# A change to a kernel

A Trainium2 kernel in raw Bass. Each change is traced through the code before it is run; then its result is given, and at the end why.

## The inputs

From the reference program:

~~~python
kernel_name = 'mk_early_fusion_d1_tok_img1024_r4_02913f'
~~~

The reference program's inputs, by name, type and shape:

~~~text
x: float32 [8, 256, 256, 3]
txt: float32 [8, 128, 256]
L0_tok_ccm: float32 [3, 3]
L0_tok_ccm_bias: float32 [3]
L0_tok_shifts: float32 [3, 16]
L0_tok_slopes: float32 [3, 16]
L0_tok_conv_w: float32 [3, 1]
L0_tok_conv_b: float32 [1]
L0_attn_W_DKV: float32 [256, 64]
L0_attn_W_UK: float32 [64, 256]
L0_attn_W_UV: float32 [64, 256]
L0_attn_W_UQ: float32 [256, 256]
L0_attn_W_O: float32 [256, 256]
L0_ffn_router_w: float32 [256, 8]
L0_ffn_w1: float32 [8, 256, 1024]
L0_ffn_w2: float32 [8, 1024, 256]
L0_ffn_bias: float32 [1, 1, 256]
~~~

## The kernel

This version passes the check below. Parts that the changes do not touch are left out, as marked.

~~~python
from contextlib import ExitStack
import numpy as np
import concourse.bass as bass
from concourse import mybir
F32 = mybir.dt.float32
F32R = mybir.dt.float32r
BF16 = mybir.dt.bfloat16
I32 = mybir.dt.int32
U32 = mybir.dt.uint32
ALU = mybir.AluOpType
ACT = mybir.ActivationFunctionType
AX_X = mybir.AxisListType.X
P = 128
B = 8
NT = 3
T = NT * P
DIM = 256
KC = DIM // P
LAT = 64
HEADS = 16
HD = DIM // HEADS
HALF = HEADS // 2
CH = 3
PTS = 16
# ... lines 25 to 33 left out
SCALE = 1.0 / np.sqrt(HD)
MASKED = -1.0e30
Q_PARTS = (0, 0, 0, 1, 1, 2)
K_PARTS = (0, 1, 2, 0, 1, 0)
# ... lines 38 to 44 stand in the diff
TOKENS = B * T
OUT_ROWS = TOKENS + P
ROW = DIM + 4
# ... lines 48 to 50 left out
NPRM = 9 + 3 + 48 + 48 + 3 + 1 + DIM
MAT_UK = KC * P + KC * DIM
MAT_WO = MAT_UK + 2 * DIM
NMAT = MAT_WO + KC * DIM + KC * E
# ... lines 55 to 61 stand in the diff
            return (where or ctx).enter_context(nc.sbuf_tensor(name, shape, dt))
        banks = [ctx.enter_context(nc.psum_tensor(f"bank{i}", [P, 512], F32)) for i in range(2)]
        s_bank = ctx.enter_context(nc.psum_tensor("s_bank", [P, 3, 512], F32))
        t_bank = ctx.enter_context(nc.psum_tensor("t_bank", [P, 3, 512], F32))
        ident = sb("ident", [P, P])
        wr = [sb(f"wr{i}", [P, NW]) for i in range(2)]
        w_in = [ctx.enter_context(nc.semaphore(f"w_in{i}")) for i in range(2)]
        sent = [ctx.enter_context(nc.semaphore(f"sent{q}")) for q in range(2)]
        sent_last = ctx.enter_context(nc.semaphore("sent_last"))
# ... lines 71 to 79 stand in the diff
    W = DIM
    KE = TOPK * E
    NG = 2
    FIRST, LAST = -1, 2 * B + 4
    def live(b):
        return 0 <= b < B
    def turn_live(n):
        return 0 <= n < 2 * B
    def late(b):
        return 2 <= b < B
    with ExitStack() as own:
        def buf(name, shape, dt=F32):
            return sb(name, shape, dt, own)
        def sem(name):
            return own.enter_context(nc.semaphore(name))
        hid = buf("hid", [P, B, NT, DIM])
# ... lines 96 to 99 left out
        eps_t = buf("eps_t", [P, NT])
# ... lines 101 to 103 left out
        prm = buf("prm", [P, NPRM])
        bias = prm[:, NPRM - DIM:NPRM]
        ccm_t = prm[:, 0:9]
        cbias = prm[:, 9:12]
        shift_t = prm[:, 12:60]
        slope_t = prm[:, 60:108]
        conv_t = prm[:, 108:111]
# ... lines 111 to 116 stand in the diff
        uk = mat[:, MAT_UK:MAT_UK + DIM]
        uv = mat[:, MAT_UK + DIM:MAT_WO]
        wo = mat[:, MAT_WO:MAT_WO + KC * DIM].rearrange("p (c n) -> p c n", c=KC)
        rw = mat[:, MAT_WO + KC * DIM:NMAT].rearrange("p (c e) -> p c e", c=KC)
        xin = [wr[q][:, 0:CH * IT * W].rearrange("p (c j w) -> p c j w", j=IT, c=CH) for q in range(2)]
# ... lines 122 to 131 left out
        part = [[buf(f"part{k}{i}", [P, T], BF16) for i in range(3)] for k in range(4)]
        qs = [[buf(f"qs{q}{h}", [SROWS, HALF, T], BF16) for h in range(2)] for q in range(2)]
        ks = [[buf(f"ks{q}{h}", [SROWS, HALF, T], BF16) for h in range(2)] for q in range(2)]
# ... lines 135 to 155 left out
        row = [buf(f"row{q}", [P, NT, ROW]) for q in range(2)]
# ... lines 157 to 168 left out
        seen = buf("seen", [P, NT + 1, KE], BF16)
# ... lines 170 to 175 left out
        slot_i = [buf(f"slot_i{q}", [P, NT, TOPK], I32) for q in range(2)]
        consts = sem("consts")
# ... lines 178 to 184 stand in the diff
        rest_in = sem("rest_in")
        text_in = [sem(f"text_in{i}") for i in range(2)]
        x_in = [sem(f"x_in{q}") for q in range(2)]
# ... lines 188 to 190 left out
        shifts_made = sem("shifts_made")
        g_base = sem("g_base")
        g_step = sem("g_step")
        relu_done = sem("relu_done")
        acc_step = sem("acc_step")
        more_step = sem("more_step")
        passed = sem("passed")
# ... lines 198 to 200 left out
        ve_done = sem("ve_done")
        rstd_done = sem("rstd_done")
# ... lines 203 to 207 left out
        qk_ps = sem("qk_ps")
        part_sb = sem("part_sb")
# ... lines 210 to 216 stand in the diff
        m_part = sem("m_part")
        mT_ps = sem("mT_ps")
        mT_sb = sem("mT_sb")
        m_in = [sem(f"m_in{i}") for i in range(NG)]
        t_ready = sem("t_ready")
# ... lines 222 to 246 left out
        res_last = sem("res_last")
        C = banks[1]
# ... lines 249 to 259 stand in the diff
            return C[:, T:T + NT * KE] if b < B - 2 else s_bank[:, 1, 0:NT * KE]
        def project_bank(b, k):
            return s_bank[:, 2, :] if b == B - 1 and k else M[0]
        def rows_bank(b, c):
# ... lines 264 to 271 stand in the diff
            return M[key] if key in (0, 1) else (s_bank if key[0] == "s" else t_bank)[:, int(key[1]), :]
        def qk_step(b, k, stage):
            return 12 * b + (EARLY_ORDER[b].index((k, stage)) if b < EARLY else 3 * k + stage) + 1
        def part_made(b, k, stage):
            if b == 0:
                mine = [(kk, i) for kk, i in EARLY_ORDER[0] if kk % 2 == k % 2]
                return (part_dve if k % 2 else part_sb), mine.index((k, stage)) + 1
# ... lines 279 to 284 stand in the diff
            def load_x(b):
# ... lines 286 to 310 stand in the diff
                    sp.dma_start(out[TOKENS:OUT_ROWS, :], empty[:, 0, 0:DIM]).then_inc(zeroed, 16)
                share = SLOTS // P // PIECES
                flat = slot_rows.rearrange("(a p) d -> p a d", p=P)
                sp.dma_start(flat[:, i * share:(i + 1) * share, :],
                             empty[:, :, :].to_broadcast([P, share, ROW])).then_inc(zeroed, 16)
            def store(b):
                if b < B - 1:
                    sp.wait_ge(res_done, b + 1)
                else:
# ... lines 320 to 343 stand in the diff
                        store(b - 2)
                    if b + 2 == B:
                        sp.wait_ge(tok_done, B)
                        for i, w in enumerate(weight_layouts(w1, w2, 0)):
# ... lines 348 to 365 stand in the diff
        @block.gpsimd
        def _(pool):
            pool.memset(ident[:, :], 0.0).then_inc(consts, 1)
            pool.memset(eps_t[:, :], EPS).then_inc(consts, 1)
            pool.memset(neg_half[:, :], -0.5).then_inc(consts, 1)
            pool.wait_ge(consts, 3)
            pool.affine_select(out=ident[:, :], in_=ident[:, :], compare_op=ALU.not_equal, fill=1.0, base=0,
                               pattern=[[-1, P]], channel_multiplier=1).then_inc(consts, 1)
            pool.wait_ge(consts, 4)
            pool.tensor_copy(ident_b[:, :], ident[:, :]).then_inc(consts, 1)
# ... lines 376 to 380 left out
                               pattern=[[-1, P]], channel_multiplier=1).then_inc(masks, 1)
            pool.affine_select(out=mask_q[:, :], in_=mask_q[:, :], compare_op=ALU.is_ge, fill=MASKED, base=0,
# ... lines 383 to 388 stand in the diff
            pool.tensor_copy(empty[:, 0, DIM:DIM + 1].bitcast(I32), token[:, TILES:TILES + 1]).then_inc(empty_made, 1)
            pool.wait_ge(empty_made, 3)
# ... lines 391 to 399 stand in the diff
                pool.wait_ge(ve_done, b + 1)
                pool.tensor_tensor(rstd[:, :], ve[:, :], neg_half[:, :], ALU.pow).then_inc(rstd_done, 1)
            def rstds2(b):
                pool.wait_ge(var2_done, NT * b + NT)
                pool.tensor_tensor(ve2[:, :], mv2[:, :, 1], eps_t[:, :], ALU.add).then_inc(ve2_done, 1)
# ... lines 405 to 411 left out
            def send(b):
                q = b % 2
                pool.wait_ge(slot_done, b + 1)
                for k in range(TOPK):
                    for t in range(NT):
                        pool.indirect_dma_start(
                            out=slot_rows, out_offset=bass.IndirectOffsetOnAxis(ap=slot_i[q][:, t, k:k + 1], axis=0),
# ... lines 419 to 424 stand in the diff
            pool.iota(iota_i[:, :, :], pattern=[[0, TOPK], [1, E]], base=0,
                      channel_multiplier=0).then_inc(routes_ready, 1)
            pool.iota(base_i[:, :, :], pattern=[[E * CAP, TOPK], [CAP, E]], base=0,
                      channel_multiplier=0).then_inc(routes_ready, 1)
            for q in range(2):
                pool.memset(row[q][:, :, DIM + 1 + TOPK:ROW], 0.0).then_inc(routes_ready, 1)
            pool.wait_ge(routes_ready, 7)
            pool.affine_select(out=tri[:, :], in_=tri[:, :], compare_op=ALU.is_gt, fill=0.0, base=0,
# ... lines 433 to 438 stand in the diff
                if n % 2 == 0:
                    if live(b + 2):
                        rstds(b + 2)
                else:
                    if live(b - 1):
                        rstds2(b - 1)
                    if b == 2:
                        pool.wait_ge(zeroed, 16 * (PIECES + 1))
                    if live(b - 2):
                        send(b - 2)
                    if b == 1:
                        pool.wait_ge(prm_in, 16)
# ... lines 451 to 453 left out
        def _(pe):
            last = {}
            def scores(n, p, grp):
                b, half = n // 2, n % 2
                m = 4 * n + p
                if p == 0 and grp == 0:
                    pe.wait_ge(stack_in[half], 16 * NL * (b + 1))
                if m == 0 and grp == 0:
                    for i in range(3):
                        release(f"s{i}")
                if m:
                    pe.wait_ge(s_read, 2 * (m - 1) + grp + 1)
                q, k = qs[b % 2][half], ks[b % 2][half]
                for i in range(2):
                    h = 2 * p + i
                    for j in BANK_TILES[grp]:
                        dst, w = s_region(s_bank, j, i)
# ... lines 471 to 473 left out
            def shifted_scores(n, p, unit):
                b, half = n // 2, n % 2
                at = 3 * (4 * n + p) + unit
                if p % 2 == 0 and unit == 0:
# ... lines 478 to 485 stand in the diff
                    pe.wait_ge(exp_done, at - 1)
                q, k = qs[b % 2][half], ks[b % 2][half]
                bank = t_bank[:, at % 2, :]
                for h, j, col in (((2 * p, 0, 0), (2 * p, 2, T)), ((2 * p, 1, 0), (2 * p + 1, 1, 2 * P)),
                                  ((2 * p + 1, 0, 0), (2 * p + 1, 2, T)))[unit]:
# ... lines 491 to 493 left out
                mm.then_inc(t_ready, 1)
# ... lines 495 to 510 left out
            def values(n, grp):
                G = NG * n + grp
                b, half = n // 2, n % 2
# ... lines 514 to 517 left out
                for j in range(NT):
                    for i in range(GH):
                        src = pt[:, 2 * grp + i // 2, i % 2, :]
# ... lines 521 to 539 left out
            def project(b, k):
                pe.wait_ge(cn_sb, 2 * b + 2)
                take("last" if b == B - 1 and k else 0, hid_add, 2 * b + k + 1)
                dst = project_bank(b, k)
# ... lines 544 to 548 left out
            def tokens_back(b, c, bank):
                pe.wait_ge(xn_done, NT * b + NT)
                take(bank, xnT_sb, KC * b + c + 1 if b else KC)
                for t in range(NT):
                    mm = pe.transpose(M[bank][:, t * P:(t + 1) * P], xn[:, t, c * P:(c + 1) * P], ident[:, :])
                mm.then_inc(xnT_ps, 1)
            def latents(b, bank):
                pe.wait_ge(xnT_sb, KC * b + KC)
                take(bank, ckv_sb, b + 1)
                for c in range(KC):
                    mm = pe.matmul(bank_of(bank)[:, 0:T], dkv[:, c, :], xnT[:, c, :], start=(c == 0), stop=(c == KC - 1))
                mm.then_inc(ckv_ps, 1)
            def query_key(b, k, stage):
                half, s = k // 2, k % 2
                cols = slice(half * P, (half + 1) * P)
                dst = bank_of(part_key(b, k))[:, 0:T]
                if stage == 0:
                    pe.wait_ge(xnT_sb, KC * b + KC)
                    if s:
                        pe.wait_ge(ckv_sb, b + 1)
                    take(part_key(b, k), *part_made(b, k, 2))
                    if s == 0:
                        for c in range(KC):
                            mm = pe.matmul(dst, uq[:, c, cols], xnT[:, c, :], start=(c == 0), stop=(c == KC - 1))
                    else:
                        mm = pe.matmul(dst, uk[:, cols], ckvT[:, :], start=True, stop=True)
                else:
                    pe.wait_ge(*part_made(b, k, stage - 1))
                    mm = pe.matmul(dst, minus_b[:, :], part[k][stage - 1][:, :], start=False, stop=True,
                                   skip_group_check=True)
                mm.then_inc(qk_ps, 1)
# ... lines 580 to 593 left out
            def router(b):
                pe.wait_ge(rowT_sb, KC * b + KC)
                take(route_key(b), step, ROUTER_STEPS * b + 1)
                dst = logit_bank(b)
# ... lines 598 to 602 left out
            def ranks(b):
# ... lines 604 to 607 left out
                for t in range(NT):
                    dst = rank_bank(b)[:, t * KE:(t + 1) * KE]
                    pe.matmul(dst, tri[:, :], ohb[:, t, :], start=True, stop=False)
                    mm = pe.matmul(dst, ones[:, :], seen[:, t, :], start=False, stop=True)
                mm.then_inc(rank_ps, 1)
            def turning(count):
                for _ in range(count):
# ... lines 615 to 622 stand in the diff
            pe.wait_ge(prepared, 1)
            latents(0, "C")
            for k, stage in EARLY_ORDER[0]:
# ... lines 626 to 634 stand in the diff
                nxt, cur, prev = turn_live(n + 1), turn_live(n), turn_live(n - 1)
                for p in range(4):
# ... lines 637 to 642 left out
                    if p == 1:
                        routed = not odd and live(b - 2)
# ... lines 645 to 652 left out
                    if p == 3:
                        routed = not odd and live(b - 2) and n != OVER
                        if routed:
                            ranks(b - 2)
                        if cur:
                            contexts_back(n, 0, routed)
                    if odd and p == 0 and late(b + 2):
                        tokens_back(b + 2, 1, 1)
                    if odd and p and late(b + 2):
# ... lines 662 to 671 stand in the diff
                        query_key(b + 1, 3, 2)
                    if p == 0 and prev:
                        values(n - 1, 1)
# ... lines 675 to 682 stand in the diff
                            rows_back(b - 1, 0)
# ... lines 684 to 694 left out
                    if odd:
                        if p == 2 and prev:
# ... lines 697 to 705 stand in the diff
                        if p == 1 and live(b + 1):
# ... lines 707 to 713 left out
                        if n == LAST - 2 and p == 1:
                            turning(40)
                        if n == LAST - 2 and p == 3:
                            turning(220)
                        if p == 3 and live(b + 2):
# ... lines 719 to 728 stand in the diff
                    act.wait_ge(pv_done, NG * (n - 1) + p // 2 + 1)
                act.wait_ge(t_ready, at + 1)
                bank = t_bank[:, at % 2, :]
# ... lines 732 to 736 left out
            def maxima(n, grp):
# ... lines 738 to 740 left out
                act.activation(mT[:, grp, :], M_b[0:MPARTS * GH, 0:T], ACT.Copy).then_inc(mT_sb, 1)
# ... lines 742 to 746 left out
            def contexts(n, grp):
# ... lines 748 to 751 left out
                act.activation(cx[:, grp, :], C[:, 0:T], ACT.Copy).then_inc(cx_sb, 1)
            def contexts_out(n, bank):
# ... lines 754 to 756 left out
                act.activation(cn[:, n % 2, :], M[bank][:, 0:T], ACT.Copy).then_inc(cn_sb, 1)
            def colours(b, d):
                if d == 0:
                    act.wait_ge(prm_in, 16)
                    act.wait_ge(x_in[b % 2], 16 * (b // 2 + 1))
                    if b:
                        act.wait_ge(tok_done, b)
                act.activation(g[:, d, :, :], xin[b % 2][:, 0, :, :], ACT.Identity, bias=cbias[:, d:d + 1],
                               scale=ccm_t[:, d:d + 1]).then_inc(g_base, 1)
            def relus(b, c):
                if b == 0:
                    act.wait_ge(shifts_made, 1)
                act.wait_ge(g_step, 6 * b + 4 + c)
                if b:
                    act.wait_ge(tok_done, b)
                act.activation(r[:, c, :, :], g[:, c, :, :], ACT.Relu, bias=minus_s[:, c:c + 1]).then_inc(relu_done, 1)
            def tokens_back(b, c, bank):
                act.wait_ge(xnT_ps, KC * b + c + 1)
                act.activation(xnT[:, c, :], M[bank][:, 0:T], ACT.Copy).then_inc(xnT_sb, 1)
            def latents(b, bank):
                act.wait_ge(ckv_ps, b + 1)
                act.activation(ckvT[:, :], bank_of(bank)[:, 0:T], ACT.Copy).then_inc(ckv_sb, 1)
# ... lines 779 to 785 stand in the diff
                act.wait_ge(v_ps, 2 * b + i + 1)
# ... lines 787 to 789 left out
                src = M[bank][:, 0:(2 - i) * DIM].rearrange("p (t h d) -> p t h d", h=HEADS, d=HD)
                act.activation(vb[b % 2][:, tiles, :, 0:HD], src, ACT.Copy).then_inc(v_sb, 1)
            def rows_back(b, c):
                act.wait_ge(rowT_ps, KC * b + c + 1)
                act.activation(rowT[:, c, :], rows_bank(b, c)[:, 0:T], ACT.Copy).then_inc(rowT_sb, 1)
# ... lines 795 to 797 left out
            for d in range(CH):
                colours(0, d)
            for c in range(CH):
                relus(0, c)
            for d in range(CH):
# ... lines 803 to 817 stand in the diff
                for p in range(4):
                    if p == 3 and prev:
                        contexts_out(n - 1, 0 if odd else 1)
                    if odd and p and late(b + 2):
# ... lines 822 to 830 left out
                    if odd and p == 0 and late(b + 2):
                        tokens_back(b + 2, 1, 1)
                    if odd and p and late(b + 2):
# ... lines 834 to 839 stand in the diff
                        exps(n, p, 1)
# ... lines 841 to 844 left out
                    if odd and p and late(b + 2):
# ... lines 846 to 853 stand in the diff
                        relus(b + 2, 2)
                    if not odd and p == 2 and live(b - 2):
# ... lines 856 to 862 left out
                    if not odd and p == 0 and live(b + 2):
                        relus(b + 2, 0)
# ... lines 865 to 873 stand in the diff
                        rows_back(b - 1, 1)
                    if not odd and p == 3 and live(b + 2):
                        tokens_back(b + 2, 0, 1)
        @block.vector
        def _(dve):
# ... lines 879 to 904 left out
            def normalise(n, grp):
# ... lines 906 to 908 left out
                src = C[:, 0:T].rearrange("p (j h c) -> p j h c", j=NT, h=GH)[:, :, :, 0:HD]
                dst = cxn[n % 2][:, :, grp * GH * HD:(grp + 1) * GH * HD].rearrange("p j (h c) -> p j h c", c=HD)
                by = rs[:, grp, :, :].rearrange("p j (h o) -> p j h o", o=1).to_broadcast([P, NT, GH, HD])
                dve.tensor_tensor(dst, src, by, ALU.mult).then_inc(cxn_done, 1)
            def residual(b, k):
                dve.wait_ge(wo_ps, 2 * b + k + 1)
                tiles = slice(0, 2) if k == 0 else slice(2, 3)
                src = project_bank(b, k)[:, 0:(2 - k) * DIM].rearrange("p (t d) -> p t d", d=DIM)
                dve.tensor_tensor(hid[:, b, tiles, :], hid[:, b, tiles, :], src, ALU.add).then_inc(hid_add, 1)
            def colours(b, i):
                c, d = 1 + i // CH, i % CH
                if c == 1:
                    dve.wait_ge(g_base, CH * b + d + 1)
                else:
                    dve.wait_ge(g_step, 6 * b + d + 1)
# ... lines 924 to 931 stand in the diff
                                          ALU.mult, ALU.add).then_inc(acc_step, 1)
                    else:
                        dve.wait_ge(acc_step, CH * b + c)
                        dve.scalar_tensor_tensor(out=acc, in0=r[:, c, :, :],
                                                 scalar=curve_w[:, c * PTS:c * PTS + 1], in1=acc,
                                                 op0=ALU.mult, op1=ALU.add).then_inc(acc_step, 1)
            def curve_rest(b):
                dve.wait_ge(acc_step, CH * b + CH)
                dve.sem_inc(passed, 1)
                with dve.If(more_points):
                    with dve.Fori(1, PTS) as i:
# ... lines 943 to 946 left out
                        for c in range(CH):
                            dve.wait_ge(more_step, done + CH + c)
                            dve.scalar_tensor_tensor(out=acc, in0=r[:, c, :, :],
                                                     scalar=curve_w[:, bass.ds(c * PTS + i, 1)], in1=acc,
                                                     op0=ALU.mult, op1=ALU.add).then_inc(more_step, 1)
                        dve.wait_ge(more_step, done + 2 * CH)
                        dve.sem_inc(passed, 1)
                dve.tensor_scalar(hid[:, b, 0:IT, :], acc, 0.0, 1.0, ALU.max, ALU.min).then_inc(tok_done, 1)
            def norms(b):
                if b < 2:
                    dve.wait_ge(text_in[b], 16)
                dve.bn_stats(stats[:, NT - 1, :], hid[:, b, NT - 1, :]).then_inc(ln_step, 1)
                dve.wait_ge(tok_done, b + 1)
                for t in range(IT):
                    dve.bn_stats(stats[:, t, :], hid[:, b, t, :]).then_inc(ln_step, 1)
# ... lines 962 to 967 left out
            def scaled(b):
                dve.wait_ge(rstd_done, b + 1)
                if b:
                    dve.wait_ge(xnT_ps, KC * b)
                for t in range(NT):
                    dve.tensor_scalar(xn[:, t, :], hid[:, b, t, :], mv[:, t, 0:1], rstd[:, t:t + 1],
                                      ALU.subtract, ALU.mult).then_inc(xn_done, 1)
            def norms2(b):
                dve.wait_ge(hid_add, 2 * b + 2)
                for t in range(NT):
                    dve.bn_stats(stats2[:, t, :], hid[:, b, t, :]).then_inc(ln2_step, 1)
# ... lines 979 to 1049 left out
            def tokens_back(b, c, bank):
                dve.wait_ge(xnT_ps, KC * b + c + 1)
                dve.tensor_copy(xnT[:, c, :], M[bank][:, 0:T]).then_inc(xnT_sb, 1)
            def keys(b, k, stage):
                dve.wait_ge(qk_ps, qk_step(b, k, stage))
                dve.tensor_copy(part[k][stage][:, :], bank_of(part_key(b, k))[:, 0:T]).then_inc(part_dve, 1)
            def last_residual(b):
                dve.wait_ge(row_done, (NT + 1) * b + NT + 1)
# ... lines 1058 to 1094 stand in the diff
            scaled(1)
            for n in range(FIRST, LAST):
                b, odd = n // 2, n % 2
# ... lines 1098 to 1173 left out
def experts(nc, common, wr, w_in, routed, w1, w2, slot_rows, out):
# ... lines 1175 to 1177 left out
    NX = 4
    with ExitStack() as own:
        def buf(name, shape, dt=F32):
            return sb(name, shape, dt, own)
        def sem(name):
            return own.enter_context(nc.semaphore(name))
# ... lines 1184 to 1194 left out
        x_in = [sem(f"e_x_in{i}") for i in range(NX)]
# ... lines 1196 to 1210 left out
        PIECE = 256
        PIECES = [slice(at, at + PIECE) for at in range(0, NW, PIECE)]
# ... lines 1213 to 1287 left out
        def _(act):
            def rows(u):
# ... lines 1290 to 1293 left out
            def hidden(u, f):
                at = steps(u) + f
# ... lines 1296 to 1329 left out
        def _(dve):
            def rows(u):
# ... lines 1332 to 1334 left out
            def hidden(u, f):
                at = steps(u) + f
# ... lines 1337 to 1355 left out
        def _(pe):
            def transpose_rows(u):
                rows = xr[u % NX]
# ... lines 1359 to 1365 left out
            def hidden(u, f):
# ... lines 1367 to 1374 left out
                parts = [(w, xx, c) for c in range(KC) for w, xx in ((w1h, xh[k]), (w1h, xl[k]), (w1l, xh[k]))]
# ... lines 1376 to 1379 left out
            def result(u, f):
# ... lines 1381 to 1385 left out
                for t in range(CT):
                    rows = slice(t * P, (t + 1) * P)
# ... lines 1388 to 1406 left out
def laid_out(inputs):
    def by_rows(a, cols=None):
        a = np.asarray(a)
        rows = KC * P
        wide = np.zeros((rows, cols or a.shape[1]), a.dtype)
        wide[:a.shape[0], :a.shape[1]] = a
        return wide.reshape(KC, P, -1).transpose(1, 0, 2).reshape(P, -1)
    def of(name):
# ... lines 1415 to 1423 stand in the diff
    import concourse.bacc as _bacc
    from concourse.bass_utils import run_bass_kernel_spmd as _run
    nc = _bacc.Bacc("TRN2", target_bir_lowering=False, num_devices=1)
    arrays, args = {}, []
    for name, data in laid_out(inputs).items():
# ... lines 1429 to 1434 left out
~~~

## The check

Each version is built for the chip and then run in the instruction-level simulator with its race detector on. The run must end, and the outputs must be finite and agree with the reference within bounds. A version can fail by a data race, a semaphore race, a deadlock, NaN or inf, wrong values, a read of memory that it has not written, or a refusal by the build. The simulator fills memory that was never written with NaN and refuses most reads of bytes that still belong to an earlier tile.

## Change 1, to the kernel above

~~~diff
--- before.py
+++ after.py
@@ -38,7 +38,6 @@
 MROW = len(Q_PARTS) * HD
 MPARTS = 2
 SROWS = MROW + MPARTS
-PROWS = 3 * HD
 GH = 4
 BANK_TILES = ((0, 2), (1,))
 NW = KC * FFN
@@ -55,7 +54,6 @@
 def rows_to_all(ap, n):
     return bass.AP(tensor=ap.tensor, offset=ap.offset, ap=[[0, P], [1, n]])
 def build(nc, x, txt, params, mats, w1, w2, out):
-    qk_scratch = nc.dram_tensor("qk_scratch", [B, 2, 2, PROWS, HALF, T], BF16, kind="Internal").ap()
     slot_rows = nc.dram_tensor("slot_rows", [SLOTS, ROW], F32, kind="Internal").ap()
     with ExitStack() as ctx:
         def sb(name, shape, dt=F32, where=None):
@@ -71,9 +69,9 @@
         res_out = ctx.enter_context(nc.semaphore("res_out"))
         common = (ident, banks, s_bank, t_bank, sb)
         routed = (sent, sent_last, res_out)
-        front(nc, common, wr, w_in, routed, x, txt, params, mats, w1, w2, qk_scratch, slot_rows, out)
+        front(nc, common, wr, w_in, routed, x, txt, params, mats, w1, w2, slot_rows, out)
         experts(nc, common, wr, w_in, routed, w1, w2, slot_rows, out)
-def front(nc, common, wr, w_in, routed, x, txt, params, mats, w1, w2, qk_scratch, slot_rows, out):
+def front(nc, common, wr, w_in, routed, x, txt, params, mats, w1, w2, slot_rows, out):
     ident, banks, s_bank, t_bank, sb = common
     sent, sent_last, res_out = routed
     IT = NT - 1
@@ -111,6 +109,7 @@
         convb_t = prm[:, 111:112]
         curve_w = buf("curve_w", [P, CH * PTS])
         minus_s = buf("minus_s", [P, CH])
+        warm = buf("warm", [P, NT])
         mat = buf("mat", [P, NMAT])
         dkv = mat[:, 0:KC * P].rearrange("p (c n) -> p c n", c=KC)
         uq = mat[:, KC * P:KC * P + KC * DIM].rearrange("p (c n) -> p c n", c=KC)
@@ -178,7 +177,8 @@
         masks = sem("masks")
         ones_made = sem("ones_made")
         minus_made = sem("minus_made")
-        stack_ready = sem("stack_ready")
+        curve_made = sem("curve_made")
+        warm_made = sem("warm_made")
         routes_ready = sem("routes_ready")
         prm_in = sem("prm_in")
         mats_in = sem("mats_in")
@@ -210,7 +210,6 @@
         part_dve = sem("part_dve")
         v_ps = sem("v_ps")
         v_sb = sem("v_sb")
-        spilled = [sem(f"spilled{h}") for h in range(2)]
         stack_in = [sem(f"stack_in{h}") for h in range(2)]
         s_ready = sem("s_ready")
         s_read = sem("s_read")
@@ -249,11 +248,9 @@
         OVER = 2 * B
         M = [banks[0], t_bank[:, 2, :]]
         M_b = banks[0][:, :].bitcast(BF16)
-        Q_RUNS = ((0, 0, 1, 3), (3, 1, 1, 2), (5, 2, 1, 1))
-        K_RUNS = ((0, 0, 3, 1), (3, 0, 2, 1), (5, 0, 1, 1))
-        NL = len(Q_RUNS) + len(K_RUNS)
+        NL = len(Q_PARTS) + len(K_PARTS)
         AT = (0, T + P, T)
-        PIECES = 6
+        PIECES = 4
         def logit_bank(b):
             return C[:, T:T + NT * E] if b < B - 2 else s_bank[:, 0, 0:NT * E]
         def rank_bank(b):
@@ -264,8 +261,8 @@
             return M[1] if b == B - 1 and c else M[0]
         EARLY = 2
         EARLY_ORDER = (((0, 0), (1, 0), (2, 0), (0, 1), (1, 1), (3, 0), (0, 2), (1, 2), (2, 1), (3, 1), (2, 2), (3, 2)),
-                       tuple((k, i) for i in range(3) for k in range(4)))
-        EARLY_BANKS = (("s0", "s1", "s2", "t0"), (1, "C", "t0", "t1"))
+                       tuple((k, i) for half in ((0, 1), (2, 3)) for i in range(3) for k in half))
+        EARLY_BANKS = (("s0", "s1", "s2", "t0"), (1, "C", 1, "C"))
         def bank_of(key):
             if key == "C":
                 return C
@@ -279,6 +276,15 @@
             return part_sb, qk_step(b, k, stage) - 6
         def part_key(b, k):
             return EARLY_BANKS[b][k] if b < EARLY else 1
+        def stack(queue, b, k, stage):
+            half, s = k // 2, k % 2
+            dst = (ks if s else qs)[b % 2][half]
+            queue.wait_ge(*part_made(b, k, stage))
+            if b >= 2 and stage == 0:
+                queue.wait_ge(t_ready, 12 * (2 * (b - 2) + half + 1))
+            for at, piece in enumerate(K_PARTS if s else Q_PARTS):
+                if piece == stage:
+                    queue.dma_start(dst[at * HD:(at + 1) * HD], part[k][stage][:, :]).then_inc(stack_in[half], 16)
         block = own.enter_context(nc.Block())
         @block.sync
         def _(sp):
@@ -286,25 +292,6 @@
                 if b >= 2:
                     sp.wait_ge(g_step, 6 * (b - 2) + 6)
                 sp.dma_start(xin[b % 2].rearrange("p c j w -> p (c j w)"), x[b]).then_inc(x_in[b % 2], 16)
-            def spill(b, k, stages=range(3)):
-                half, s = k // 2, k % 2
-                for i in stages:
-                    sp.wait_ge(*part_made(b, k, i))
-                    rows = qk_scratch[b, half, s, i * HD:(i + 1) * HD]
-                    sp.dma_start(rows.rearrange("d h t -> h d t"), part[k][i][:, :]).then_inc(spilled[half], 16)
-            def load_stack(b, half):
-                sp.wait_ge(spilled[half], 16 * 6 * (b + 1))
-                if b >= 2:
-                    sp.wait_ge(t_ready, 12 * (2 * (b - 2) + half + 1))
-                for s, dst, runs in ((0, qs[b % 2][half], Q_RUNS), (1, ks[b % 2][half], K_RUNS)):
-                    scratch = qk_scratch[b, half, s]
-                    for at, piece, parts, times in runs:
-                        src = scratch[piece * HD:(piece + 1) * HD].rearrange("r h t -> r (h t)")
-                        row, row_el = list(src.ap[0]), list(src.ap[1])
-                        again = [HD * row[0] if parts > 1 else 0, parts * times]
-                        src = bass.AP(tensor=src.tensor, offset=src.offset, ap=[row, again, row_el])
-                        to = dst[at * HD:(at + parts * times) * HD].rearrange("r h t -> r (h t)")
-                        sp.dma_start(to, src).then_inc(stack_in[half], 16)
             def empty_rows(i):
                 if i == 0:
                     sp.wait_ge(empty_made, 3)
@@ -320,24 +307,28 @@
                     sp.wait_ge(res_last, 1)
                 sp.dma_start(out[b * T:(b + 1) * T, :].rearrange("(t p) d -> p t d", p=P),
                              hid[:, b, :, :]).then_inc(res_out, 16)
-            sp.dma_start(prm[:, :], rows_to_all(params, NPRM)).then_inc(prm_in, 16)
+            load_x(0)
+            sp.wait_ge(x_in[0], 16)
             sp.dma_start(mat[:, 0:MAT_WO], mats[:, 0:MAT_WO]).then_inc(mats_in, 16)
+            load_x(1)
             sp.dma_start(mat[:, MAT_WO:NMAT], mats[:, MAT_WO:NMAT]).then_inc(rest_in, 16)
+            sp.dma_start(hid[:, 1:B, NT - 1, :], txt[1:B].rearrange("b p d -> p b d")).then_inc(text_in[1], 16)
             load_x(2)
-            for i in range(2):
-                empty_rows(i)
-            for half in range(2):
-                for i in range(3):
-                    spill(0, 2 * half, (i,))
-                    spill(0, 2 * half + 1, (i,))
-                load_stack(0, half)
+            for i in range(3):
+                stack(sp, 0, 0, i)
+            for i in range(3):
+                for k in (2, 3):
+                    stack(sp, 0, k, i)
             for n in range(FIRST, LAST):
                 b = n // 2
                 if n % 2 == 0:
-                    if live(b + 1):
-                        load_stack(b + 1, 0)
-                    if live(b + 1) and b + 1 >= EARLY:
-                        spill(b + 1, 3)
+                    if b + 1 == 1:
+                        for i in range(3):
+                            for k in (2, 3):
+                                stack(sp, 1, k, i)
+                    elif live(b + 1):
+                        for i in range(3):
+                            stack(sp, b + 1, 3, i)
                     if live(b + 2) and live(b + 4):
                         load_x(b + 4)
                     if live(b - 2):
@@ -348,18 +339,17 @@
                             sp.dma_start(wr[i][:, :].rearrange("p (c f) -> p c f", f=w.shape[2]),
                                          w).then_inc(w_in[i], 16)
                 else:
-                    if live(b + 1) and b + 1:
-                        load_stack(b + 1, 1)
                     if b + 2 == 1:
                         for i in range(3):
-                            for k in range(4):
-                                spill(1, k, (i,))
+                            for k in (0, 1):
+                                stack(sp, 1, k, i)
                         load_x(3)
                     elif live(b + 2):
                         for k in range(3):
-                            spill(b + 2, k)
-                if 2 <= n + 3 < PIECES:
-                    empty_rows(n + 3)
+                            for i in range(3):
+                                stack(sp, b + 2, k, i)
+                if 0 <= n < PIECES:
+                    empty_rows(n)
             for i in range(2):
                 sp.wait_ge(w_in[i], 16)
             sp.wait_ge(zeroed, 16 * (PIECES + 1))
@@ -383,6 +373,12 @@
                                pattern=[[-1, P]], channel_multiplier=1).then_inc(masks, 1)
             pool.affine_select(out=mask_k[:, :], in_=mask_k[:, :], compare_op=ALU.is_ge, fill=MASKED, base=0,
                                pattern=[[1, P]], channel_multiplier=-1).then_inc(masks, 1)
+            pool.wait_ge(prm_in, 16)
+            pool.tensor_scalar(minus_s[:, :], shift_t.rearrange("p (c n) -> p c n", c=CH)[:, :, 0], -1.0, None,
+                               ALU.mult).then_inc(shifts_made, 1)
+            for c in range(CH):
+                pool.tensor_scalar(curve_w[:, c * PTS:(c + 1) * PTS], slope_t[:, c * PTS:(c + 1) * PTS],
+                                   conv_t[:, c:c + 1], None, ALU.mult).then_inc(curve_made, 1)
             pool.memset(empty[:, :, :], 0.0).then_inc(empty_made, 1)
             pool.iota(token[:, :], pattern=[[P, TILES + 1]], base=0, channel_multiplier=1).then_inc(empty_made, 1)
             pool.wait_ge(empty_made, 2)
@@ -391,9 +387,8 @@
             for q in range(2):
                 pool.memset(vb[q][:, :, :, HD:2 * HD], 1.0).then_inc(ones_made, 1)
             pool.wait_ge(ones_made, 2)
-            for q, h in ((0, 0), (0, 1), (1, 1)):
-                pool.memset(ks[q][h][MROW:SROWS, :, :], -1.0).then_inc(minus_made, 1)
-            pool.wait_ge(minus_made, 3)
+            pool.memset(ks[0][0][MROW:SROWS, :, :], -1.0).then_inc(minus_made, 1)
+            pool.wait_ge(minus_made, 1)
             def rstds(b):
                 pool.wait_ge(var_done, NT * b + NT)
                 pool.tensor_tensor(ve[:, :], mv[:, :, 1], eps_t[:, :], ALU.add).then_inc(ve_done, 1)
@@ -419,6 +414,9 @@
                             in_=row[q][:, t, :], in_offset=None, bounds_check=SLOTS - 1,
                             oob_is_err=False).then_inc(sent_last if b == B - 1 and k else sent[q], 16)
             rstds(0)
+            for q, h in ((0, 1), (1, 0), (1, 1)):
+                pool.memset(ks[q][h][MROW:SROWS, :, :], -1.0).then_inc(minus_made, 1)
+            pool.wait_ge(minus_made, 4)
             pool.memset(tri[:, :], 1.0).then_inc(routes_ready, 1)
             pool.memset(ones[:, :], 1.0).then_inc(routes_ready, 1)
             pool.memset(seen[:, :, :], 0.0).then_inc(routes_ready, 1)
@@ -433,6 +431,8 @@
                                pattern=[[1, P]], channel_multiplier=-1).then_inc(routes_ready, 1)
             pool.tensor_copy(iota_e[:, :, :], iota_i[:, :, :]).then_inc(routes_ready, 1)
             pool.tensor_copy(base[:, :, :], base_i[:, :, :]).then_inc(routes_ready, 1)
+            for i in range(3):
+                stack(pool, 0, 1, i)
             rstds(1)
             for n in range(FIRST, LAST):
                 b = n // 2
@@ -478,8 +478,7 @@
                     pe.wait_ge(m_in[p // 2], 16 * MPARTS * (n + 1))
                     if n == 0 and p == 0:
                         pe.wait_ge(ones_made, 2)
-                        pe.wait_ge(minus_made, 3)
-                        pe.wait_ge(stack_ready, 1)
+                        pe.wait_ge(minus_made, 4)
                 if at < 2:
                     release(f"t{at}")
                 else:
@@ -615,8 +614,8 @@
                     pe.matmul(t_bank[:, 1, 0:P], ident_b[:, :], ident_b[:, :], start=True, stop=True)
             pe.wait_ge(consts, 5)
             pe.wait_ge(masks, 6)
-            pe.wait_ge(relu_done, 1)
-            turning(60)
+            pe.wait_ge(relu_done, CH)
+            turning(56)
             for c in range(KC):
                 tokens_back(0, c, c)
             pe.wait_ge(mats_in, 16)
@@ -626,9 +625,7 @@
                 query_key(0, k, stage)
             for i in range(2):
                 token_values(0, i, i)
-            turning(40)
-            for c in range(KC):
-                tokens_back(1, c, c)
+            turning(24)
             pe.wait_ge(rest_in, 16)
             for n in range(FIRST, LAST):
                 b, odd = n // 2, n % 2
@@ -662,10 +659,19 @@
                         query_key(b + 2, p - 1, 1)
                     if not odd and p == 0 and late(b + 1):
                         query_key(b + 1, 3, 1)
+                    if n == FIRST and p == 3:
+                        for k in (0, 1):
+                            query_key(1, k, 1)
+                    if n == 0 and p < 2:
+                        for k in (2, 3):
+                            query_key(1, k, 2 * p)
                     if cur:
                         shifted_scores(n, p, 1)
                     if nxt:
                         scores(n + 1, p, 1)
+                    if n == 0 and p == 0:
+                        for k in (2, 3):
+                            query_key(1, k, 1)
                     if odd and p and late(b + 2):
                         query_key(b + 2, p - 1, 2)
                     if not odd and p == 0 and late(b + 1):
@@ -675,8 +681,8 @@
                     if p == 2 and cur:
                         values(n, 0)
                     if odd:
-                        if p == 0 and live(b + 2):
-                            latents(b + 2, 1 if late(b + 2) else 0)
+                        if p == 0 and late(b + 2):
+                            latents(b + 2, 1)
                         if p == 0 and live(b - 1) and n < OVER:
                             project(b - 1, 1)
                         if p == 3 and live(b - 1):
@@ -697,9 +703,14 @@
                             contexts_out(n - 1, 0)
                         if late(b + 2):
                             query_key(b + 2, p, 0)
-                        if b + 2 == 1 and p:
-                            for k in range(4):
-                                query_key(1, k, p - 1)
+                        if n == FIRST and p == 0:
+                            for c in range(KC):
+                                tokens_back(1, c, c)
+                        if n == FIRST and p == 1:
+                            latents(1, 0)
+                        if n == FIRST and p >= 2:
+                            for k in (0, 1):
+                                query_key(1, k, 2 * (p - 2))
                         if p == 3 and live(b - 1):
                             rows_back(b - 1, 1)
                     else:
@@ -719,10 +730,10 @@
                             tokens_back(b + 2, 0, 1)
         @block.scalar
         def _(act):
-            act.dma_start(xin[0].rearrange("p c j w -> p (c j w)"), x[0]).then_inc(x_in[0], 16)
+            act.dma_start(prm[:, :], rows_to_all(params, NPRM)).then_inc(prm_in, 16)
             act.dma_start(hid[:, 0, NT - 1, :], txt[0]).then_inc(text_in[0], 16)
-            act.dma_start(xin[1].rearrange("p c j w -> p (c j w)"), x[1]).then_inc(x_in[1], 16)
-            act.dma_start(hid[:, 1:B, NT - 1, :], txt[1:B].rearrange("b p d -> p b d")).then_inc(text_in[1], 16)
+            act.wait_ge(consts, 3)
+            act.activation(warm[:, :], eps_t[:, :], ACT.Identity).then_inc(warm_made, 1)
             def exps(n, p, unit):
                 at = 3 * (4 * n + p) + unit
                 if unit == 0 and p % 2 == 0 and n:
@@ -779,7 +790,7 @@
             def query_key(b, k, stage):
                 act.wait_ge(qk_ps, qk_step(b, k, stage))
                 if b:
-                    act.wait_ge(spilled[k // 2], 16 * 6 * b)
+                    act.wait_ge(stack_in[k // 2], 16 * NL * b)
                 act.activation(part[k][stage][:, :], bank_of(part_key(b, k))[:, 0:T],
                                ACT.Copy).then_inc(part_sb, 1)
             def token_values(b, i, bank):
@@ -803,15 +814,17 @@
                 colours(1, d)
             tokens_back(0, 0, 0)
             latents(0, "C")
-            for k, stage in EARLY_ORDER[0]:
-                if k % 2 == 0:
-                    query_key(0, k, stage)
+            relus(1, 0)
+            query_key(0, 0, 0)
+            relus(1, 1)
+            query_key(0, 2, 0)
+            query_key(0, 0, 1)
+            relus(1, 2)
+            query_key(0, 0, 2)
+            query_key(0, 2, 1)
+            query_key(0, 2, 2)
             for i in range(2):
                 token_values(0, i, i)
-            for c in range(CH):
-                relus(1, c)
-            for c in range(KC):
-                tokens_back(1, c, c)
             for n in range(FIRST, LAST):
                 b, odd = n // 2, n % 2
                 nxt, cur, prev = turn_live(n + 1), turn_live(n), turn_live(n - 1)
@@ -834,6 +847,12 @@
                         query_key(b + 2, p - 1, 1)
                     if not odd and p == 0 and late(b + 1):
                         query_key(b + 1, 3, 1)
+                    if n == FIRST and p == 3:
+                        for k in (0, 1):
+                            query_key(1, k, 1)
+                    if n == 0 and p < 2:
+                        for k in (2, 3):
+                            query_key(1, k, 2 * p)
                     if not odd and p == 1 and live(b + 2):
                         relus(b + 2, 1)
                     if cur:
@@ -846,8 +865,11 @@
                         query_key(b + 2, p - 1, 2)
                     if not odd and p == 0 and late(b + 1):
                         query_key(b + 1, 3, 2)
-                    if odd and p == 0 and live(b + 2):
-                        latents(b + 2, 1 if late(b + 2) else 0)
+                    if odd and p == 0 and late(b + 2):
+                        latents(b + 2, 1)
+                    if n == 0 and p == 0:
+                        for k in (2, 3):
+                            query_key(1, k, 1)
                     if odd and p == 3 and live(b - 1):
                         rows_back(b - 1, 0)
                     if not odd and p == 1 and live(b + 2):
@@ -865,9 +887,14 @@
                     if not odd and p == 1 and live(b + 1):
                         token_values(b + 1, 0, 0)
                         token_values(b + 1, 1, 1)
-                    if b + 2 == 1 and odd and p:
-                        for k in range(4):
-                            query_key(1, k, p - 1)
+                    if n == FIRST and p == 0:
+                        for c in range(KC):
+                            tokens_back(1, c, c)
+                    if n == FIRST and p == 1:
+                        latents(1, 0)
+                    if n == FIRST and p >= 2:
+                        for k in (0, 1):
+                            query_key(1, k, 2 * (p - 2))
                     if odd and p and live(b + 3):
                         colours(b + 3, p - 1)
                     if odd and p == 3 and live(b - 1):
@@ -924,8 +951,8 @@
                 dve.scalar_tensor_tensor(out=g[:, d, :, :], in0=xin[b % 2][:, c, :, :],
                                          scalar=ccm_t[:, c * CH + d:c * CH + d + 1], in1=g[:, d, :, :],
                                          op0=ALU.mult, op1=ALU.add).then_inc(g_step, 1)
-            def curve(b):
-                for c in range(CH):
+            def curve(b, channels=range(CH)):
+                for c in channels:
                     dve.wait_ge(relu_done, CH * b + c + 1)
                     if c == 0:
                         dve.tensor_scalar(acc, r[:, 0, :, :], curve_w[:, 0:1], convb_t[:, 0:1],
@@ -1058,37 +1085,35 @@
                 dve.tensor_tensor(hid[:, b, :, :], hid[:, b, :, :],
                                   bias.rearrange("p (o d) -> p o d", o=1).to_broadcast([P, NT, DIM]),
                                   ALU.add).then_inc(res_last, 1)
-            dve.memset(ks[1][0][MROW:SROWS, :, :], -1.0).then_inc(stack_ready, 1)
             dve.wait_ge(prm_in, 16)
-            for c in range(CH):
-                dve.tensor_scalar(curve_w[:, c * PTS:(c + 1) * PTS], slope_t[:, c * PTS:(c + 1) * PTS],
-                                  conv_t[:, c:c + 1], None, ALU.mult).then_inc(passed, 1)
             dve.tensor_reduce(flag_f[:, 0:1], slope_t[0:1, :].rearrange("p (c n) -> p c n", c=CH)[:, :, 1:PTS],
                               mybir.AxisListType.XY, ALU.max, apply_absolute_value=True).then_inc(passed, 1)
-            dve.wait_ge(passed, CH + 1)
+            dve.wait_ge(passed, 1)
             dve.tensor_scalar(flag_i[:, :], flag_f[:, 0:1], 0.0, None, ALU.not_equal).then_inc(passed, 1)
-            dve.wait_ge(passed, CH + 2)
+            dve.wait_ge(passed, 2)
             more_points = dve.value_load(flag_i[0:1, 0:1], min_val=0, max_val=1)
-            dve.tensor_scalar(minus_s[:, :], shift_t.rearrange("p (c n) -> p c n", c=CH)[:, :, 0], -1.0, None,
-                              ALU.mult).then_inc(shifts_made, 1)
             for i in range(6):
                 colours(0, i)
             dve.wait_ge(mats_in, 16)
             dve.tensor_scalar(uq, uq, float(SCALE), None, ALU.mult).then_inc(prepared, 1)
+            dve.wait_ge(curve_made, CH)
             curve(0)
             curve_rest(0)
             norms(0)
             variances(0)
-            colours(1, 0)
             scaled(0)
             tokens_back(0, 1, 1)
-            for i, (k, stage) in enumerate(kk for kk in EARLY_ORDER[0] if kk[0] % 2):
-                if i < 3:
-                    colours(1, i + 1)
-                keys(0, k, stage)
-            for i in range(4, 6):
+            for i in range(6):
                 colours(1, i)
-            curve(1)
+            keys(0, 1, 0)
+            curve(1, (0,))
+            keys(0, 1, 1)
+            curve(1, (1,))
+            keys(0, 3, 0)
+            keys(0, 1, 2)
+            curve(1, (2,))
+            keys(0, 3, 1)
+            keys(0, 3, 2)
             curve_rest(1)
             norms(1)
             variances(1)
@@ -1415,9 +1440,11 @@
         return np.asarray(inputs[f"L0_{name}"])
     x = np.asarray(inputs["x"]).reshape(B, NT - 1, P, DIM, CH).transpose(0, 2, 4, 1, 3).reshape(B, P, -1)
     params = np.concatenate([of(f"tok_{n}").ravel() for n in _TOK] + [of("ffn_bias").ravel()])
+    def by_depth(a):
+        return a.reshape(-1, 2, HALF, HD).transpose(0, 1, 3, 2).reshape(-1, DIM)
     up = np.zeros((P, 2 * DIM), x.dtype)
-    up[:LAT] = np.concatenate([of("attn_W_UK"), of("attn_W_UV")], axis=1)
-    mats = np.concatenate([by_rows(of("attn_W_DKV"), P), by_rows(of("attn_W_UQ")), up, by_rows(of("attn_W_O")),
+    up[:LAT] = np.concatenate([by_depth(of("attn_W_UK")), of("attn_W_UV")], axis=1)
+    mats = np.concatenate([by_rows(of("attn_W_DKV"), P), by_rows(by_depth(of("attn_W_UQ"))), up, by_rows(of("attn_W_O")),
                            by_rows(of("ffn_router_w"))], axis=1)
     return {"x": x, "txt": inputs["txt"], "params": params, "mats": mats, "w1": of("ffn_w1"), "w2": of("ffn_w2")}
 def kernel(**inputs):
~~~

### Trace

1. The hunks in order.
- `PROWS`, `qk_scratch` and its argument go.
- New buffer `warm`; `stack_ready` goes, `curve_made` and `warm_made` come; `spilled` goes.
- `NL` goes from 3+3=6 to 6+6=12; `PIECES` from 6 to 4.
- `EARLY_ORDER[1]` runs k=0,1, then k=2,3; `EARLY_BANKS[1]` becomes `(1, "C", 1, "C")`.
- New `stack`: SBUF-to-SBUF DMAs from `part[k][stage]` into `qs`/`ks`, counted on `stack_in[half]`; `spill` and `load_stack` go.
- SP prologue and loop reordered; `empty_rows(n)` for n=0..3.
- Pool takes `minus_s`, `curve_w`, all four `ks` memsets and `stack(pool, 0, 1, i)`.
- PE waits `minus_made` 4 and `relu_done` CH; the work of b=1 moves into n=-1 and n=0.
- ACT loads `prm`, writes `warm`, waits on `stack_in`, interleaves `relus(1, c)`.
- DVE splits `curve(1)`, waits `curve_made`, renumbers `passed`.
- Host: `by_depth` permutes columns of W_UQ and W_UK.

2. Layout of `stack`. HD=16, HALF=8. The destination `dst[at*HD:(at+1)*HD]` is [16, 8, 384]; the source is [128, 384]; both hold 49152 bf16 elements. `by_depth` makes column half·128+d·8+h, so source partition d·8+h meets destination (d, h) in flat order. For `by_rows(by_depth(W_UQ))` the columns stay 256. Partitions come from dim 0 on both sides and no cast occurs, so SP and Pool may both issue it. Whether the builder accepts such unequal shapes between two SBUF tensors is not in the printed lines.

3. Count on `stack_in[half]`. Q_PARTS gives 3, 2, 1 DMAs for stages 0, 1, 2; K_PARTS gives 3, 2, 1. That is 12 DMAs, 192 per b, and PE waits 192·(b+1): 192, 384, … 1536. Can a DMA of b+1 fill the count of b? Each `stack` of b+1 waits `part_made(b+1, …)`, whose ACT copy first waits `stack_in[k // 2]` ≥ 192·(b+1). No increment of b+1 exists before that value is full. The same ACT wait frees `part[k][stage]` for rewriting.

4. Overwrite of `qs`/`ks[b % 2]`. Stage 0 waits `t_ready` ≥ 12·(2(b-2)+half+1): b=2 half 0 gives 12, b=2 half 1 gives 24, b=7 half 1 gives 144. Stages 1 and 2 follow on SP, which issues only after that wait.

5. Does that `t_ready` wait stall the loop? At n=1 SP runs `stack(2, 2, 0)` with `t_ready` 24, the end of turn 1. ACT's `query_key(2, 2, ·)` needs only `stack_in[1]` ≥ 384, issued at n=0. PE's `scores(3, …)` needs 576 on half 1 in turn 2; k=2 is issued at the end of turn 1, and `stack(2, 3, i)` at n=2 depends on PE work at p=0 of that turn. Where `scores(n+1, 0, 0)` stands within p=0 decides the matter.

6. `scores(n + 1, p, 1)` is printed before `query_key(b + 1, 3, 2)`, and group 0 of the same p precedes group 1, since `s_read` counts 2(m-1)+grp+1. So at n=2, p=0, `scores(3, 0, 0)` comes before `query_key(2, 3, 2)`. It waits `stack_in[half]` for n=3: b=1, half 1, value 384. Step 5 misread the turn: turn 3 is b=1, and b=2 half 1 is turn 5, scored at n=4. PE does not need the value 576 until n=4, after k=3 of b=2 at n=2. This closes for late b.

7. The same for b=1. n=-1: `scores(0)` needs half 0 ≥ 192 (SP k=0, Pool k=1). n=0: `scores(1)` needs half 1 ≥ 192, from the SP prologue. n=1: half 0 ≥ 384, issued at n=-1. n=2: half 1 ≥ 384, issued at n=0. All precede their use.

8. PE against ACT at n=0, p=0. PE: (2,0), (3,0), `shifted_scores(0,0,1)`, `scores(1,0,1)`, (2,1), (3,1). ACT: (2,0), (3,0), `exps(0,0,1)`, then (2,1), (3,1). `qk_step(1, …)` runs 13..24 in order (0,0),(1,0),(0,1),(1,1),(0,2),(1,2),(2,0)…(3,2). PE issues stage 0 at n=-1 p=2 late, stage 1 at p=3 early, stage `2*(p-2)`=2 at p=3 late, then k=2,3 at n=0: p=0 stage 0, stage 1, p=1 stage 2. The order agrees on both engines, and `part_sb` = step−6 holds, with six ACT copies for b=0.

9. Banks 1 and C for b=1. `take` and `release` are left out; by their arguments `take` records the reader's semaphore for the next user. Bank 1 holds k=2's group from n=0 p=0 to p=1 early. `token_values(1, 1, 1)` comes late in p=1 on both engines, after (2,2). `tokens_back(2, 0, 1)` comes at p=3. C is next written by `values(0, 0)` at p=2; its body is left out. On ACT the copy (3,2) at p=1 precedes `exps(0,1,1)`, one of the exps that `values` reads. `router` and `ranks` start at b=2. The other banks' `start=True` matmuls leave these groups' bits alone.

10. Prologue of b=1. DVE `colours(1, i)` needs `g_base` 4..6, which ACT issues after `tok_done` 1. `relus(1,0)` waits `g_step` 10, met before `keys(0,1,0)`; DVE's `tokens_back(0,1,1)` precedes it, so ACT's `latents(0)` passes. `curve(1,(0,))` waits `relu_done` 4; `keys(0,1,1)` needs step 5, which needs ACT (0,0), after `relus(1,0)`. `curve(1,(2,))` needs `relus(1,2)`, after ACT (0,1), step 4. No cycle forms. The `keys` order (1,0),(1,1),(3,0),(1,2),(3,1),(3,2) equals `mine`, as does ACT's (0,0),(2,0),(0,1),(0,2),(2,1),(2,2).

11. SP order. `load_x(2)` waits `g_step` 6, which of the loads needs only `prm` and x[0]. `norms(1)` waits `text_in[1]`, issued earlier. `load_x(3)` waits `g_step` 12. Pool's `stack(pool,0,1,i)` waits `part_dve` 1, 2, 4, needing `rstds(0)`, which precedes it; `rstds(1)` follows and `var_done` does not depend on it.

12. Memsets of `ks` rows 96..97: three now follow `rstds(0)`; PE waits 4 before the first shifted score. `stack` writes rows 0..95 only. The reading rows of `scores` are left out. PE reaches `scores` only after Pool's `stack` DMAs, issued behind `pool.wait_ge(minus_made, 4)`.

13. `passed`. The prologue added 3+1+1=5 increments before the change and adds 2 now. `curve_rest` does `sem_inc(passed, 1)`, and lines 943 to 946, inside `If(more_points)`, are left out. These lines are not in the diff, so they cannot be traced. Each prologue increment is awaited (1, then 2) before the next.

14. New operands and constants. Pool's `tensor_scalar` works in SBUF after `prm_in` 16; ACT waits `shifts_made`, DVE `curve_made` 3. `warm` reads `eps_t` after `consts` 3; Pool waits 3 itself before the fourth increment. `PIECES`=4: `zeroed` reaches 16·5=80 with four pieces plus the `out` rows; `share` depends on SLOTS, left out. `empty_rows` now precede Pool's wait at b=2.

15. Weighing. No printed line shows a fault. The riskiest new access is the `stack` DMA over `qs`/`ks` and the rewrite of `part`, closed by the `t_ready` wait and `act.wait_ge(stack_in[k // 2], 16 * NL * b)`. Open risks lie in unprinted parts: acceptance of the unequal DMA shapes between two SBUF tensors, any wait on `passed`, and the hand-over of C. The version should pass.

Verdict before the run: it passes the check (chance of passing: 66 in 100).

### Result

The version failed with a data race.

~~~text
RaceCondition: Serialization hazard (Pool instruction with Q7 core 6 writing SBUF partitions 96-111 then Pool instruction with Q7 core 0 writing SBUF partitions 96-111): the earlier instruction is Pool instruction #28 and engine Pool is only synchronized with Pool instructions through #27 when the current instruction issues; two Q7 cores both reading, or both writing, the same 16 SBUF partitions at the same time can corrupt data and hang the Pool engine (seen on trn2 hardware). Make the Pool engine wait for the earlier instruction's completion before it issues the current one.
Earlier instruction:
I-443 :  PL TensorTensor wait:S[ve_done]>=1 out=[dt.float32@rstd_set:[[3, 128], [1, 3]]] in=[dt.float32@ve_set:[[3, 128], [1, 3]], dt.float32@neg_half_set:[[3, 128], [1, 3]]] op=AluOpType.pow  update:S[rstd_done]++1
Current instruction:
I-444 :  PL Memset out=[dt.bfloat16@ks01_set+294912:[[3072, 2], [1, 3072]]] mode=Const constant=49024  update:S[minus_made]++1
~~~

## Trying a fix

Pool's `rstds(0)` ends with the `ALU.pow` that writes `rstd`: start partition 0, 128 partitions. Q7 cores are counted from the operand's start partition, so core 6 writes 96-111. The next Pool instruction, the memset of `ks[0][1][MROW:SROWS]`, starts at partition 96 with two rows, so its core 0 serves the same group. Inside `rstds`, Pool waits for `ve_done`, but not for the pow's `rstd_done`; hence #27 is covered and #28 is not. The change set this off by placing `for q, h in ((0, 1), (1, 0), (1, 1))` directly behind `rstds(0)`. Pool must wait for the pow before that loop, which keeps the new order. The first memset stands behind `ones_made`, and `minus_made` 4 covers the later full-width writes.

~~~diff
--- before.py
+++ after.py
@@ -415,4 +415,5 @@
                             oob_is_err=False).then_inc(sent_last if b == B - 1 and k else sent[q], 16)
             rstds(0)
+            pool.wait_ge(rstd_done, 1)
             for q, h in ((0, 1), (1, 0), (1, 1)):
                 pool.memset(ks[q][h][MROW:SROWS, :, :], -1.0).then_inc(minus_made, 1)
~~~

The pow of `rstds(0)` is the first to raise `rstd_done`, so a wait for 1 orders its completion before all three memsets. The pow needs nothing that comes after the wait, so no cycle forms, and `rstds(1)` raises the count only later in Pool's own order. The memsets use one core and are awaited. The remaining risk is a second fault in the new DMAs or in the bank hand-over through left-out lines. Chance of passing: 77 in 100.

The patched version stopped with an error in the simulator.

~~~text
RuntimeError: Attempt to update semaphore #145 stack_in0 in software dma but it must start at 0 and instead its value is 64
~~~

### A second try, on top of the first

The serialization hazard is gone; the run now shows a second fault that it hid. A semaphore must be 0 at its first software-DMA update. The Trainium skill's DMA page makes DMAs issued from GpSimd software-generated and those from SP hardware-generated, and asks for one dedicated semaphore that is 0 at first use. The change's `stack(pool, 0, 1, i)` raises `stack_in[0]`, which SP's `stack(sp, 0, 0, i)` raises too. SP's stage 0 gives 3·16=48, and one DMA of stage 1 makes the 64 in the message. A repair has to keep the two kinds off one semaphore. A separate Pool semaphore would split both the PE and the ACT count; issuing k=1 from SP, as every later b does, leaves all counts as they are. No other printed `stack` call uses Pool.

~~~diff
--- before.py
+++ after.py
@@ -316,5 +316,6 @@
             load_x(2)
             for i in range(3):
-                stack(sp, 0, 0, i)
+                for k in (0, 1):
+                    stack(sp, 0, k, i)
             for i in range(3):
                 for k in (2, 3):
@@ -433,6 +434,4 @@
             pool.tensor_copy(iota_e[:, :, :], iota_i[:, :, :]).then_inc(routes_ready, 1)
             pool.tensor_copy(base[:, :, :], base_i[:, :, :]).then_inc(routes_ready, 1)
-            for i in range(3):
-                stack(pool, 0, 1, i)
             rstds(1)
             for n in range(FIRST, LAST):
~~~

All `stack_in` increments now come from SP, still 12 DMAs or 192 per half and b, so the PE and ACT waits hold. SP now also waits for `part_dve` 1, 2 and 4; those DVE copies need x[1] and the matrices, which SP issued earlier, so no cycle forms. Pool merely reaches `rstds(1)` without those waits. The remaining risk is a later fault that this stop hid, in the bank hand-over or in left-out waits. Chance of passing: 75 in 100.

The patched version passed the check.

The second run shows the hazard gone with the wait added, and the last run passes with both patches; neither version was run on a chip. Both faults are cured. The patches give up the overlap of pow and memsets and Pool's share of the stacking.

"one DMA of stage 1 makes the 64" is inferred: the message names no contributors.

## Why change 1 failed

Two rules decide the case. By the first message, two Q7 cores must not both read, or both write, the same 16 partitions at once, even in different tensors; the Trainium skill, GPSIMD Engine Reference, adds that consecutive Pool instructions are no barrier between cores. The message reports corruption and hangs on trn2 hardware.

By the second message, a semaphore updated by a software DMA must start at 0. Before the change, all printed DMAs on `stack_in` came from SP, and two of the three moved memsets stood between `pool.wait_ge(ones_made, 2)` and `pool.wait_ge(minus_made, 3)`, the third on DVE.

The trace in hindsight. Step 12 reached the first fault and looked only downstream: "three now follow `rstds(0)`; PE waits 4 before the first shifted score." It checked who reads rows 96..97, and not what Pool was still executing when the first of those memsets issued. The diff showed the gap: the removed loop begins right after `pool.wait_ge(ones_made, 2)`, the added loop right after `rstds(0)`.

The second fault was in reach of steps 2 and 3. Step 2 let SP and Pool both issue the DMA by looking at partitions and casts; step 3 added up the increments of both queues. Neither asked whether the two kinds of DMA may share `stack_in[0]`. The count of 192 is right, and the patched version keeps it with SP alone.

Step 15, "No printed line shows a fault", is therefore false. The counts in steps 3, 4, 10, 11 and 13 recount correctly, and step 6 already corrects step 5.

To carry over. When a Pool instruction is moved, count the Q7 cores from the start partition of its operands. Where another Pool instruction before or after it uses a different core on the same 16 partitions, and both read or both write there, check that Pool waits for the earlier one's completion before it issues the later one, even if the two use different tensors. Compare the wait that preceded it at its old place with what precedes it at the new one. When a DMA is spread over SP and Pool, check the semaphore as well as the count: a semaphore must be 0 at its first update by a software DMA, so nothing else, such as a DMA from SP, may have left it above 0.
